# A change to a kernel

A Trainium2 kernel in raw Bass. Each change is traced through the code before it is run; then its result is given, and at the end why.

## The inputs

From the reference program:

~~~python
kernel_name = 'mk_adj_resnorm_d1_adj_r2_368dfd'
_drawn_inputs = setup_inputs
def setup_inputs(seed: int=0):
    np.random.seed(seed)
    _w = jnp.asarray
    def _rec_inputs():
        import jax
        import jax.numpy as jnp
        _gk = jax.random.key(seed)
        x = -0.0005963 + 1.001 * jax.random.normal(jax.random.fold_in(_gk, 1), (2048, 256), jnp.float32)
        _a = jax.random.bernoulli(jax.random.fold_in(_gk, 2), 0.0078125, (2048, 2048))
        _a = jnp.logical_or(_a, jnp.swapaxes(_a, -1, -2))
        _a = jnp.logical_or(_a, jnp.eye(2048, dtype=bool))
        _af = _a.astype(jnp.float32)
        adj = _af
        return (x, adj)
    x, adj = _rec_inputs()
    def _L0_gnn_setup():
        import jax, jax.numpy as jnp
        import numpy as np
        N = 3072
        D_IN = 256
        D_OUT = 256
        DENSITY = 0.005
        key = jax.random.key(seed)
        ks = jax.random.split(key, 12)
        x = jax.random.normal(ks[0], (N, D_IN), dtype=jnp.float32)
        adj_a = (jax.random.uniform(ks[1], (N, N)) < DENSITY).astype(jnp.float32)
        adj_b = (jax.random.uniform(ks[2], (N, N)) < DENSITY).astype(jnp.float32)
        W_sa = jax.random.normal(ks[3], (D_IN, D_OUT), dtype=jnp.float32) * (1.414 / np.sqrt(D_IN + D_OUT))
        a_sa = jax.random.normal(ks[4], (1, 2 * D_OUT), dtype=jnp.float32) * (1.414 / np.sqrt(1 + 2 * D_OUT))
        stdv = 1.0 / np.sqrt(D_OUT)
        W_gcnb = jax.random.uniform(ks[5], (D_IN, D_OUT), minval=-stdv, maxval=stdv, dtype=jnp.float32)
        b_gcnb = jax.random.uniform(ks[6], (D_OUT,), minval=-stdv, maxval=stdv, dtype=jnp.float32)
        s = 1.0 / np.sqrt(2 * D_IN)
        Wa = jax.random.uniform(ks[7], (1, 2 * D_IN), minval=-s, maxval=s, dtype=jnp.float32)
        ba = jax.random.uniform(ks[8], (1,), minval=-s, maxval=s, dtype=jnp.float32)
        Wb = jax.random.uniform(ks[9], (1, 2 * D_IN), minval=-s, maxval=s, dtype=jnp.float32)
        bb = jax.random.uniform(ks[10], (1,), minval=-s, maxval=s, dtype=jnp.float32)
        return {'x': x, 'adj_a': adj_a, 'adj_b': adj_b, 'W_sa': W_sa, 'a_sa': a_sa, 'W_gcnb': W_gcnb, 'b_gcnb': b_gcnb, 'Wa': Wa, 'ba': ba, 'Wb': Wb, 'bb': bb}
    _L0_gnn_all = _L0_gnn_setup()
    _L0_gnn_in = {k: v for k, v in _L0_gnn_all.items() if k in ('W_sa', 'a_sa', 'W_gcnb', 'b_gcnb', 'Wa', 'ba', 'Wb', 'bb')}
    del _L0_gnn_all
    return {'x': x, 'adj': adj, 'L0_gnn_W_sa': _L0_gnn_in['W_sa'], 'L0_gnn_a_sa': _L0_gnn_in['a_sa'], 'L0_gnn_W_gcnb': _L0_gnn_in['W_gcnb'], 'L0_gnn_b_gcnb': _L0_gnn_in['b_gcnb'], 'L0_gnn_Wa': _L0_gnn_in['Wa'], 'L0_gnn_ba': _L0_gnn_in['ba'], 'L0_gnn_Wb': _L0_gnn_in['Wb'], 'L0_gnn_bb': _L0_gnn_in['bb']}
def setup_inputs(seed=0):
    import zlib
    import numpy as np
    out = dict(_drawn_inputs(seed))
    spreads = {}
    factors = {'L0_gnn_a_sa': 5.401, 'L0_gnn_b_gcnb': 8.0, 'L0_gnn_Wa': 4.394}
    for name, (base, spread) in spreads.items():
        noise = np.random.default_rng([zlib.crc32(name.encode()), seed]).standard_normal(out[name].shape)
        drawn = base * np.exp(spread * noise) if base else spread * noise
        out[name] = jnp.asarray(drawn.astype(out[name].dtype))
    for name, factor in factors.items():
        out[name] = (out[name] * factor).astype(out[name].dtype)
    return out
~~~

## The kernel

This version passes the check below. Parts that the changes do not touch are left out, as marked.

~~~python
from contextlib import ExitStack
import math
import concourse.bass as bass
from concourse import mybir
F32 = mybir.dt.float32
F16 = mybir.dt.float16
BF16 = mybir.dt.bfloat16
ALU = mybir.AluOpType
ACT = mybir.ActivationFunctionType
AX = mybir.AxisListType
MAXABS = bass.bass_isa.ReduceOp.absmax
MAX = bass.bass_isa.ReduceOp.max
P = 128
N = 2048
D = 256
KT = D // P
JT = N // P
IB = 512
NB = N // IB
IT = IB // P
GJ = 4
NG = JT // GJ
RC = 2 * D + 4
HC = D + 1
G0 = D + 2
GC = D + 2
ST = 8
SF = 4
# ... lines 29 to 35 stand in the diff
BIG = 1e30
TINY = 1e-30
UNSCALE = 1.0 / (XTOP * XTOP * RDOWN)
def graph_layer(nc, xT, xrows, adjT, w_rhs, w_small, w_saT, a_cols, b_row, gate_bias, expo, out):
    with ExitStack() as ctx:
        def sb(name, shape, dt):
            return ctx.enter_context(nc.sbuf_tensor(name, shape, dt))
        def psum(name):
            return ctx.enter_context(nc.psum_tensor(name, [P, 512], F32))
        def sem(name):
            return ctx.enter_context(nc.semaphore(name))
        x_t = sb("x_t", [P, KT, N], F32)
        x_parts = sb("x_parts", [P, 2, KT * N], F16)
        x_hi, x_lo = x_parts[:, 0, :], x_parts[:, 1, :]
        w_f = sb("w_f", [P, KT, 2 * D], F32)
        w_hi = sb("w_hi", [P, KT, 2 * D], F16)
        w_lo = sb("w_lo", [P, KT, 2 * D], F16)
        w6 = sb("w6", [P, KT, 6], F32)
        wsat = sb("wsat", [P, KT, D], F32)
        acols = sb("acols", [P, KT, 2], F32)
        ones = sb("ones", [P, P], F32)
        vl_wide = sb("vl_wide", [P, KT, P], F32)
        peaks = sb("peaks", [P, NB + 2], F32)
# ... lines 59 to 61 left out
        scale = sb("scale", [P, 2], F32)
# ... lines 63 to 65 left out
        s6 = sb("s6", [P, JT, 6], F32)
# ... lines 67 to 70 left out
        expo_q = sb("expo_q", [P, 1], F32)
# ... lines 72 to 78 left out
        sl_wide = sb("sl_wide", [P, N], F32)
        adj = sb("adj", [P, NB * JT * IB], F16)
        miss = sb("miss", [P, 2, GJ * IB], BF16)
        relu_s = sb("relu_s", [P, SF, IB], F32)
        f_32 = sb("f_32", [P, SF, IB], F32)
        f_hi = sb("f_hi", [P, ST, IB], F16)
        f_lo = sb("f_lo", [P, ST, IB], F16)
        r_hi = sb("r_hi", [P, JT, RC], F16)
        r_lo = sb("r_lo", [P, JT, RC], F16)
        x_r = sb("x_r", [P, JT, D], F32)
        mix_a, mix_b, mix_c, th = (x_t[:, k, h * IT * D:(h + 1) * IT * D].rearrange("p (t d) -> p t d", t=IT)
                                   for k in range(KT) for h in range(2))
        late = x_parts[:].rearrange("p a b -> p (a b)").bitcast(F32)
        res = late[:, 0:IT * D].rearrange("p (t d) -> p t d", t=IT)
        att_s = late[:, IT * D:IT * (D + GC)].rearrange("p (t d) -> p t d", t=IT)
        gcn_s = late[:, IT * (D + GC):IT * (D + 2 * GC)].rearrange("p (t d) -> p t d", t=IT)
        z = sb("z", [P, IT, 2], F32)
        th_z = sb("th_z", [P, IT, 2], F32)
        gate = sb("gate", [P, IT, 2], F32)
        den = sb("den", [P, IT], F32)
        rden = sb("rden", [P, IT], F32)
        alpha = sb("alpha", [P, IT], F32)
        alpha2 = sb("alpha2", [P, IT], F32)
        beta = sb("beta", [P, IT], F32)
        stats = sb("stats", [P, IT, 6], F32)
        mean2 = sb("mean2", [P, IT], F32)
        spread = sb("spread", [P, IT], F32)
        diff = sb("diff", [P, IT], F32)
        diff2 = sb("diff2", [P, IT], F32)
        mean = sb("mean", [P, IT], F32)
        var_in = sb("var_in", [P, IT], F32)
# ... lines 110 to 115 stand in the diff
        w_loaded = sem("w_loaded")
        misc_loaded = sem("misc_loaded")
        x_loaded = [sem(f"x_loaded{c}") for c in range(NB)]
        peak_parts = sem("peak_parts")
        rows_loaded = sem("rows_loaded")
        adj_dma = [sem(f"adj_dma{i}") for i in range(4)]
        adj_ready = sem("adj_ready")
        ones_set = sem("ones_set")
        v_done = sem("v_done")
        v_copied = sem("v_copied")
        vl_set = sem("vl_set")
        s6_done = sem("s6_done")
        s6_copied = sem("s6_copied")
        sl_done = sem("sl_done")
        sl_copied = sem("sl_copied")
        peaks_done = sem("peaks_done")
        top_done = sem("top_done")
        dve_step = sem("dve_step")
        scale_set = sem("scale_set")
        nsr_top_done = sem("nsr_top_done")
        shift_done = sem("shift_done")
        expo_set = sem("expo_set")
        q_done = sem("q_done")
        wh_done = sem("wh_done")
        w_split = sem("w_split")
        xh_done = sem("xh_done")
        xl_done = sem("xl_done")
        r_done = sem("r_done")
        rh_done = sem("rh_done")
        rl_done = sem("rl_done")
        r_cols = sem("r_cols")
        miss_set = sem("miss_set")
        relu_done = sem("relu_done")
        f32_done = sem("f32_done")
        fh_done = sem("fh_done")
        fl_done = sem("fl_done")
        sums_done = sem("sums_done")
        unit_used = sem("unit_used")
        att_out = sem("att_out")
        gcn_out = sem("gcn_out")
        z_set = sem("z_set")
        thz_done = sem("thz_done")
        gate_set = sem("gate_set")
        mixa_done = sem("mixa_done")
        mixc_done = sem("mixc_done")
# ... lines 161 to 166 stand in the diff
        stats_done = sem("stats_done")
        res_out = sem("res_out")
        stored = sem("stored")
# ... lines 170 to 175 stand in the diff
            if it == IT - 1 and not isinstance(b, int):
                eng.wait_ge(unit_used, b * JT + JT)
            else:
                eng.wait_ge(sums_done, b * (IT - 1) + it + 1)
        @block.sync
        def _(sp):
            sp.dma_start(wsat[:], w_saT).then_inc(v_loaded, 16)
            sp.dma_start(acols[:], a_cols).then_inc(v_loaded, 16)
# ... lines 184 to 194 stand in the diff
                sp.dma_start(out[:, bass.ds(b * IT, IT), :],
                             x_r[:, bass.ds(b * IT, IT), :]).then_inc(stored, 16)
            for m in range(JT - IT, JT):
                sp.wait_ge(res_out, m + 1)
                sp.dma_start(out[:, m, :], x_r[:, m, :]).then_inc(stored, 16)
            sp.wait_ge(stored, (NB - 1 + IT) * 16)
        @block.gpsimd
        def _(pool):
            def load_adj(n):
                pool.dma_start(adj[:, n * GJ * IB:(n + 1) * GJ * IB],
                               adjT[:, n * GJ * IB:(n + 1) * GJ * IB]).then_inc(adj_dma[n % 4], 16)
            def landed(n):
                pool.wait_ge(adj_dma[n % 4], 16 * (n // 4 + 1))
                pool.sem_inc(adj_ready, 1)
            pool.wait_ge(x_loaded[NB - 1], 16)
            load_adj(0)
            pool.wait_ge(peaks_done, 1)
            nc.gpsimd.partition_all_reduce(top[:], peaks_w[:], P, MAXABS).then_inc(top_done, 1)
            load_adj(1)
            landed(0)
            pool.wait_ge(nsr_top_done, 1)
            nc.gpsimd.partition_all_reduce(shift[:], nsr_top[:], P, MAX).then_inc(shift_done, 1)
            load_adj(2)
            load_adj(3)
            for n in range(4, NB * NG):
                load_adj(n)
                landed(n - 3)
            for n in range(NB * NG - 3, NB * NG):
                landed(n)
            pool.wait_ge(misc_loaded, 16 * 3)
            with pool.Fori(0, NB - 1) as b:
                pool.wait_ge(var_set, b + 1)
                nc.gpsimd.tensor_tensor(rstd[:], var_eps[:], halfpow[:], ALU.pow).then_inc(rstd_done, 1)
            for it in range(IT):
                pool.wait_ge(var_set, NB + it)
                nc.gpsimd.tensor_tensor(rstd[:, it:it + 1], var_eps[:, it:it + 1], halfpow[:, it:it + 1],
# ... lines 231 to 262 stand in the diff
                                     scale=scale[:, 1:2]).then_inc(wh_done, 1)
# ... lines 264 to 292 stand in the diff
            def gated_bias(it, gates):
                act.wait_ge(gate_set, gates)
                nc.scalar.activation(mix_a[:, it, :], bg[:], ACT.Copy,
                                     scale=gate[:, it, 1:2]).then_inc(mixa_done, 1)
            def tanh_mix(b, it):
                act.wait_ge(mixc_done, b * IT + it + 1)
# ... lines 299 to 315 stand in the diff
                gated_bias(it, NB + it)
                tanh_mix(NB - 1, it)
        @block.vector
        def _(dve):
            chain = [0]
            def link(ins):
                chain[0] += 1
                ins.then_inc(dve_step, 1)
                dve.wait_ge(dve_step, chain[0])
            def missing(b, g):
                dve.wait_ge(adj_ready, b * NG + g + 1)
                nc.vector.tensor_scalar(miss[:, g % 2, :], adj[:, bass.ds((b * NG + g) * GJ * IB, GJ * IB)],
                                        0.0, BIG, ALU.is_equal, ALU.mult).then_inc(miss_set, 1)
            def masked_relu(n, b, jt):
                dve.wait_ge(miss_set, b * NG + jt // GJ + 1)
                if not isinstance(n, int) or n >= SF:
                    dve.wait_ge(f32_done, n - SF + 1)
                nc.vector.scalar_tensor_tensor(
# ... lines 334 to 351 stand in the diff
                    out=x_lo3[:, :, c * IB:(c + 1) * IB], in0=x_t[:, :, c * IB:(c + 1) * IB],
                    scalar=scale[:, 0:1], in1=x_hi3[:, :, c * IB:(c + 1) * IB],
                    op0=ALU.mult, op1=ALU.subtract).then_inc(xl_done, 1)
# ... lines 355 to 373 stand in the diff
            nc.vector.tensor_scalar(peaks_w[:], peaks_m[:], TINY, None, ALU.max).then_inc(peaks_done, 1)
            dve.wait_ge(top_done, 1)
            link(nc.vector.reciprocal(inv[:], top[:]))
            nc.vector.tensor_scalar(scale[:], inv[:], XTOP, None, ALU.mult).then_inc(scale_set, 1)
            nc.vector.tensor_scalar(unscale[:], top[:, 0:1], top[:, 1:2], UNSCALE, ALU.mult, ALU.mult)
            dve.wait_ge(scale_set, 1)
            link(nc.vector.tensor_scalar(rscale[:], scale[:, 0:1], scale[:, 1:2], RDOWN, ALU.mult, ALU.mult))
            for k in range(KT):
                dve.wait_ge(wh_done, k + 1)
                nc.vector.scalar_tensor_tensor(out=w_lo[:, k, :], in0=w_f[:, k, :], scalar=scale[:, 1:2],
                                               in1=w_hi[:, k, :], op0=ALU.mult,
                                               op1=ALU.subtract).then_inc(w_split, 1)
            x_low(0)
            dve.wait_ge(s6_copied, 1)
            link(nc.vector.tensor_scalar(nsr[:], s6[:, :, 5], -LEAK, None, ALU.mult))
            nc.vector.tensor_reduce(nsr_top[:], nsr[:], AX.X, ALU.max).then_inc(nsr_top_done, 1)
            link(nc.vector.tensor_scalar(u_f[:], s6[:, :, 0:2], rscale[:], None, ALU.mult))
            link(nc.vector.tensor_copy(r_hi[:, :, G0 + D:G0 + D + 2], u_f[:]))
            nc.vector.tensor_tensor(r_lo[:, :, G0 + D:G0 + D + 2], u_f[:], r_hi[:, :, G0 + D:G0 + D + 2],
                                    ALU.subtract).then_inc(r_cols, 1)
            dve.wait_ge(misc_loaded, 16 * 3)
            for c in range(2):
                nc.vector.tensor_scalar(zc[:, :, c], s6[:, :, 2 + c], zbias[:, c:c + 1], None, ALU.add)
            dve.wait_ge(shift_done, 1)
            nc.vector.tensor_scalar(expo_q[:], shift[:], -FSHIFT, None, ALU.add)
# ... lines 399 to 427 stand in the diff
                                               in1=zc[:, bass.ds(b * IT, IT), :], op0=ALU.mult,
                                               op1=ALU.add).then_inc(z_set, 1)
                dve.wait_ge(att_out, (b + 1) * IT + IT)
                block_link(b, 0, nc.vector.tensor_tensor(den[:], att_s[:, :, D], q[:, bass.ds(b * IT, IT)],
                                                         ALU.mult))
                block_link(b, 1, nc.vector.tensor_scalar(den[:], den[:], EPS_SUM, None, ALU.add))
                block_link(b, 2, nc.vector.reciprocal(rden[:], den[:]))
                block_link(b, 3, nc.vector.tensor_tensor(alpha[:], rden[:], q_un[:, bass.ds(b * IT, IT)],
                                                         ALU.mult))
            def gates_out(b):
                dve.wait_ge(thz_done, b + 1)
                nc.vector.tensor_scalar(gate[:], th_z[:], 0.5, 0.5, ALU.mult, ALU.add).then_inc(gate_set, 1)
                dve.wait_ge(gate_set, b + 1)
                nc.vector.tensor_scalar(beta[:], gate[:, :, 1], unscale[:], None, ALU.mult)
                block_link(b, 4, nc.vector.tensor_tensor(alpha2[:], alpha[:], gate[:, :, 0], ALU.mult))
            def mix(b, it, gcn_in, att_in):
                dve.wait_ge(mixa_done, b * IT + it + 1)
                nc.vector.scalar_tensor_tensor(out=mix_b[:, it, :], in0=gcn_in, scalar=beta[:, it:it + 1],
                                               in1=mix_a[:, it, :], op0=ALU.mult,
                                               op1=ALU.add).then_inc(mixb_done, 1)
                dve.wait_ge(mixb_done, b * IT + it + 1)
                nc.vector.scalar_tensor_tensor(out=mix_c[:, it, :], in0=att_in, scalar=alpha2[:, it:it + 1],
                                               in1=mix_b[:, it, :], op0=ALU.mult,
                                               op1=ALU.add).then_inc(mixc_done, 1)
            def residual(b, it):
                dve.wait_ge(th_done, b * IT + it + 1)
                nc.vector.scalar_tensor_tensor(out=res[:, it, :], in0=th[:, it, :], scalar=0.5,
                                               in1=x_r[:, bass.ds(b * IT + it, 1), :], op0=ALU.mult,
                                               op1=ALU.add).then_inc(res_done, 1)
                dve.wait_ge(res_done, b * IT + it + 1)
                nc.vector.bn_stats(stats[:, it, :], res[:, it, :]).then_inc(stats_done, 1)
            def variance(b):
                dve.wait_ge(stats_done, b * IT + IT)
                nc.vector.tensor_tensor(mean2[:], stats[:, :, 1], stats[:, :, 4], ALU.add)
                nc.vector.tensor_tensor(spread[:], stats[:, :, 2], stats[:, :, 5], ALU.add)
                block_link(b, 5, nc.vector.tensor_tensor(diff[:], stats[:, :, 1], stats[:, :, 4], ALU.subtract))
                nc.vector.tensor_scalar(mean[:], mean2[:], 0.5, None, ALU.mult)
                nc.vector.tensor_scalar(var_in[:], spread[:], 1.0 / D, EPS_VAR, ALU.mult, ALU.add)
# ... lines 466 to 498 stand in the diff
                wait_sums(dve, NB - 1, it)
                nc.vector.scalar_tensor_tensor(out=z[:, it, :], in0=gcn[it][:, D:D + 2], scalar=unscale[:],
                                               in1=zc[:, m, :], op0=ALU.mult, op1=ALU.add).then_inc(z_set, 1)
                link(nc.vector.tensor_scalar(den[:, one], att[it][:, D:D + 1], q[:, m:m + 1], EPS_SUM, ALU.mult,
                                             ALU.add))
                link(nc.vector.reciprocal(rden[:, one], den[:, one]))
                dve.wait_ge(thz_done, NB + it)
                nc.vector.tensor_scalar(gate[:, it, :], th_z[:, it, :], 0.5, 0.5, ALU.mult,
                                        ALU.add).then_inc(gate_set, 1)
                dve.wait_ge(gate_set, NB + it)
                nc.vector.tensor_scalar(beta[:, one], gate[:, it, 1:2], unscale[:], None, ALU.mult)
                link(nc.vector.tensor_scalar(alpha2[:, one], rden[:, one], q_un[:, m:m + 1], gate[:, it, 0:1],
                                             ALU.mult, ALU.mult))
            def finish(it):
                m, one = (NB - 1) * IT + it, slice(it, it + 1)
                residual(NB - 1, it)
                dve.wait_ge(stats_done, m + 1)
                link(nc.vector.bn_aggr(mv[:, it, :], stats[:, it, :]))
                nc.vector.tensor_scalar(var_eps[:, one], mv[:, it, 1:2], EPS_VAR, None,
                                        ALU.add).then_inc(var_set, 1)
                dve.wait_ge(rstd_done, NB + it)
                nc.vector.tensor_scalar(x_r[:, m, :], res[:, it, :], mv[:, it, 0:1], rstd[:, one], ALU.subtract,
                                        ALU.mult).then_inc(res_out, 1)
            for it in range(IT):
                gates_of(it)
                mix(NB - 1, it, gcn[it][:, 0:D], att[it][:, 0:D])
                finish(it)
        @block.tensor
        def _(pe):
            pe.wait_ge(v_loaded, 16 * 3)
            for k in range(KT):
                for dk in range(KT):
# ... lines 531 to 567 stand in the diff
            last = NB - 1
            def adj_part(b, jt, it):
                a = adj[:, bass.ds((b * JT + jt) * IB + it * P, P)]
                if jt == 0:
                    pe.wait_ge(gcn_out, b * IT + it + 1)
                nc.tensor.matmul(gcn[it][:, 0:GC], a, r_hi[:, jt, G0:RC], start=(jt == 0), stop=False,
                                 skip_group_check=True)
                nc.tensor.matmul(gcn[it][:, 0:GC], a, r_lo[:, jt, G0:RC], start=False, stop=(jt == JT - 1),
                                 skip_group_check=True)
            def high_part(b, jt, it):
                f = f_hi[:, jt % ST, it * P:(it + 1) * P]
                if jt == 0:
                    pe.wait_ge(att_out, b * IT + it + 1)
                nc.tensor.matmul(att[it][:, 0:HC], f, r_hi[:, jt, 0:HC], start=(jt == 0), stop=False,
                                 skip_group_check=True)
                nc.tensor.matmul(att[it][:, 0:D], f, r_lo[:, jt, 0:D], start=False, stop=False,
                                 skip_group_check=True)
            def low_part(b, jt, it):
                ins = nc.tensor.matmul(att[it][:, 0:HC], f_lo[:, jt % ST, it * P:(it + 1) * P],
                                       r_hi[:, jt, 0:HC], start=False, stop=(jt == JT - 1),
                                       skip_group_check=True)
                if jt == JT - 1 and (it < IT - 1 or b is last):
# ... lines 590 to 613 stand in the diff
            with pe.Fori(0, NB - 1) as b:
                for jt in range(JT):
                    unit(b, jt).then_inc(unit_used, 1)
            for jt in range(JT - ST):
                unit(last, jt).then_inc(unit_used, 1)
            pe.wait_ge(adj_ready, NB * NG)
            for it in range(IT):
# ... lines 621 to 630 stand in the diff
    import numpy as np
    import concourse.bacc as bacc
    from concourse.bass_utils import run_bass_kernel_spmd
    x, adj = np.asarray(x), np.asarray(adj)
    w_sa, w_g = np.asarray(L0_gnn_W_sa), np.asarray(L0_gnn_W_gcnb)
    a_sa, wa, wb = np.asarray(L0_gnn_a_sa)[0], np.asarray(L0_gnn_Wa)[0], np.asarray(L0_gnn_Wb)[0]
    def rows(m):
        return np.ascontiguousarray(m.reshape(-1, P, m.shape[-1]).transpose(1, 0, 2))
    arrays = {
        "in_xT": rows(np.ascontiguousarray(x.T)),
        "in_xrows": rows(x),
        "in_adjT": np.ascontiguousarray(
            adj.T.reshape(JT, P, NB, IB).transpose(1, 2, 0, 3).reshape(P, NB * JT * IB)),
        "in_w": rows(np.concatenate([w_sa, w_g], axis=1)),
        "in_w_small": rows(np.stack([wa[:D], wb[:D], wa[D:], wb[D:]], axis=1)),
        "in_w_saT": rows(np.ascontiguousarray(w_sa.T)),
        "in_a_cols": rows(np.stack([a_sa[:D], a_sa[D:]], axis=1)),
        "in_b_row": np.ascontiguousarray(np.asarray(L0_gnn_b_gcnb)),
        "in_gate_bias": np.concatenate([np.asarray(L0_gnn_ba), np.asarray(L0_gnn_bb)]),
        "in_exponent": np.full((IT,), -0.5, np.float32),
    }
    nc = bacc.Bacc("TRN2", target_bir_lowering=False, num_devices=1)
# ... lines 653 to 659 left out
~~~

## The check

Each version is built for the chip and then run in the instruction-level simulator with its race detector on. The run must end, and the outputs must be finite and agree with the reference within bounds. A version can fail by a data race, a semaphore race, a deadlock, NaN or inf, wrong values, a read of memory that it has not written, or a refusal by the build. The simulator fills memory that was never written with NaN and refuses most reads of bytes that still belong to an earlier tile. The race detector takes semaphore waits and drains, with what follows from them, as order. Queue order serves between TensorE's matmuls and transposes, except in the row-tile case below; on another engine it does not order a compute instruction's write after an earlier compute instruction's read, whatever the distance. It also counts as data races, when nothing orders them, two engines on one PSUM bank and 32-partition quadrant, reads included; two matmuls from different row tiles of one tiling mode into one bank and quadrant; and two Pool instructions in which different Q7 cores both read or both write the same 16 partitions, the cores being counted from each operand's start partition. A wait on an engine's compute instruction covers its earlier compute instructions. Most reads of SBUF or PSUM bytes last written under another tensor's name are refused, padding included.

## Change 1, to the kernel above

~~~diff
--- before.py
+++ after.py
@@ -29,7 +29,7 @@
 LEAK = 0.01
 EPS_SUM = 1e-5
 EPS_VAR = 1e-5
-PRE = 4
+PRE = 2
 FSHIFT = 14 * math.log(2.0)
 XTOP = 2.0 ** 14
 RDOWN = 2.0 ** -21
@@ -110,6 +110,7 @@
         mv = sb("mv", [P, IT, 2], F32)
         var_eps = sb("var_eps", [P, IT], F32)
         rstd = sb("rstd", [P, IT], F32)
+        nmr = sb("nmr", [P, IT], F32)
         att = [psum(f"att{i}") for i in range(IT)]
         gcn = [psum(f"gcn{i}") for i in range(IT)]
         v_loaded = sem("v_loaded")
@@ -161,6 +162,7 @@
         th_done = sem("th_done")
         var_set = sem("var_set")
         rstd_done = sem("rstd_done")
+        norm_set = sem("norm_set")
         half_added = sem("half_added")
         mixb_done = sem("mixb_done")
         res_done = sem("res_done")
@@ -170,6 +172,9 @@
         block = ctx.enter_context(nc.Block())
         x_hi3 = x_hi.rearrange("p (k i) -> p k i", k=KT)
         x_lo3 = x_lo.rearrange("p (k i) -> p k i", k=KT)
+        r_banks = [*att, *gcn[2:]]
+        def r_bank(t):
+            return r_banks[t % len(r_banks)][:].rearrange("p (h d) -> p h d", h=2)
         def halves(r, t):
             return r[:, t, 0:2 * G0].rearrange("p (h d) -> p h d", h=2)[:, :, 0:D]
         def wait_sums(eng, b, it):
@@ -184,11 +189,12 @@
             sp.dma_start(w6[:, :, 0:4], w_small).then_inc(v_loaded, 16)
             for c in range(NB):
                 sp.dma_start(x_t[:, :, c * IB:(c + 1) * IB], xT[:, :, c * IB:(c + 1) * IB]).then_inc(x_loaded[c], 16)
-            sp.dma_start(w_f[:], w_rhs).then_inc(w_loaded, 16)
+                if c == 1:
+                    sp.dma_start(w_f[:], w_rhs).then_inc(w_loaded, 16)
             sp.dma_start(zbias[:], gate_bias.partition_broadcast(P)).then_inc(misc_loaded, 16)
             sp.dma_start(bg[:], b_row.partition_broadcast(P)).then_inc(misc_loaded, 16)
             sp.dma_start(halfpow[:], expo.partition_broadcast(P)).then_inc(misc_loaded, 16)
-            sp.wait_ge(adj_ready, 1)
+            sp.wait_ge(adj_ready, NG)
             sp.dma_start(x_r[:], xrows).then_inc(rows_loaded, 16)
             with sp.Fori(0, NB - 1) as b:
                 sp.wait_ge(res_out, b * IT + IT)
@@ -231,32 +237,34 @@
                                         ALU.pow).then_inc(rstd_done, 1)
         @block.scalar
         def _(act):
-            def exp_f(n, jt):
-                act.wait_ge(relu_done, n + 1)
-                if not isinstance(n, int) or n >= SF:
-                    act.wait_ge(fl_done, n - SF + 1)
+            def exp_f(p, h, jt):
+                act.wait_ge(relu_done, 2 * p + h + 1)
+                if h == 0 and (not isinstance(p, int) or 2 * p >= SF):
+                    act.wait_ge(fl_done, p - SF // 2 + 1)
                 nc.scalar.activation(f_32[:, jt % SF, :], relu_s[:, jt % SF, :], ACT.Exp,
                                      bias=expo_f[:, jt:jt + 1], scale=-(1.0 - LEAK)).then_inc(f32_done, 1)
-            def cast_f(n, jt):
-                act.wait_ge(f32_done, n + 1)
-                if not isinstance(n, int) or n >= ST:
-                    act.wait_ge(unit_used, n - ST + 1)
-                nc.scalar.copy(f_hi[:, jt % ST, :], f_32[:, jt % SF, :]).then_inc(fh_done, 1)
-            def step(n, jt):
-                exp_f(n, jt)
-                if not isinstance(n, int) or n >= 1:
-                    cast_f(n - 1, (jt - 1) % JT)
+            def cast_f(p, jt):
+                act.wait_ge(f32_done, 2 * p + 2)
+                if not isinstance(p, int) or 2 * p >= ST:
+                    act.wait_ge(unit_used, 2 * p - ST + 2)
+                nc.scalar.copy(f_hi[:, jt % ST:jt % ST + 2, :], f_32[:, jt % SF:jt % SF + 2, :])\
+                  .then_inc(fh_done, 1)
+            def pair(p, jt):
+                exp_f(p, 0, jt)
+                exp_f(p, 1, jt + 1)
+                if not isinstance(p, int) or p >= 1:
+                    cast_f(p - 1, (jt - 2) % JT)
             def sl_copy(c):
                 act.wait_ge(sl_done, c + 1)
-                nc.scalar.copy(sl_wide[:, c * IB:(c + 1) * IB], att[c][:]).then_inc(sl_copied, 1)
+                nc.scalar.copy(sl_wide[:, c * IB:(c + 1) * IB], gcn[0][:]).then_inc(sl_copied, 1)
             def x_high(c):
                 nc.scalar.activation(x_hi3[:, :, c * IB:(c + 1) * IB], x_t[:, :, c * IB:(c + 1) * IB], ACT.Copy,
                                      scale=scale[:, 0:1]).then_inc(xh_done, 1)
             act.wait_ge(v_done, 1)
             nc.scalar.copy(w6[:, :, 4:6], gcn[0][:, 0:2 * KT].rearrange("p (k c) -> p k c", k=KT))\
               .then_inc(v_copied, 1)
-            for c in range(NB - 1):
-                sl_copy(c)
+            sl_copy(0)
+            sl_copy(1)
             act.wait_ge(scale_set, 1)
             for k in range(KT):
                 nc.scalar.activation(w_hi[:, k, :], w_f[:, k, :], ACT.Copy,
@@ -264,29 +272,36 @@
             x_high(0)
             act.wait_ge(s6_done, 1)
             nc.scalar.copy(s6[:], gcn[1][:, 0:JT * 6]).then_inc(s6_copied, 1)
-            sl_copy(NB - 1)
             x_high(1)
-            act.wait_ge(expo_set, 1)
-            nc.scalar.activation(q[:], s6[:, :, 4], ACT.Exp, bias=expo_q[:], scale=-LEAK).then_inc(q_done, 1)
             for t in range(JT):
                 act.wait_ge(r_done, t + 1)
-                nc.scalar.activation(halves(r_hi, t), att[t % IT][:].rearrange("p (h d) -> p h d", h=2),
-                                     ACT.Copy, scale=RDOWN).then_inc(rh_done, 1)
-                if t == 0 or t == IT:
+                nc.scalar.activation(halves(r_hi, t), r_bank(t), ACT.Copy, scale=RDOWN).then_inc(rh_done, 1)
+                if t == 0:
+                    act.wait_ge(expo_set, 1)
+                    nc.scalar.activation(q[:], s6[:, :, 4], ACT.Exp, bias=expo_q[:], scale=-LEAK).then_inc(q_done, 1)
+                if t == 1 or t == 1 + IT:
                     x_high(2 + t // IT)
-                if t % IT == IT - 1:
-                    step(t // IT, t // IT)
-            for n in range(PRE, JT):
-                step(n, n)
-                if n % IT == 1:
-                    g = n // IT - 1
+                if t == IT or t == 2 * IT:
+                    sl_copy(1 + t // IT)
+                if t == JT - 4:
+                    pair(0, 0)
+            for p in range(PRE // 2, JT // 2):
+                pair(p, 2 * p)
+                if p <= IT:
+                    g = p - PRE // 2
                     act.wait_ge(rows_loaded, 16)
                     nc.scalar.activation(x_r[:, g * IT:(g + 1) * IT, :], x_r[:, g * IT:(g + 1) * IT, :],
                                          ACT.Copy, bias=0.5).then_inc(half_added, 1)
-            def att_copy(b):
+            def sums_copy(b):
                 for it in range(IT):
                     wait_sums(act, b, it)
+                    nc.scalar.copy(gcn_s[:, it, :], gcn[it][:, 0:GC]).then_inc(gcn_out, 1)
                     nc.scalar.copy(att_s[:, it, 0:HC], att[it][:, 0:HC]).then_inc(att_out, 1)
+            def normalise(b):
+                act.wait_ge(norm_set, b + 1)
+                for it in range(IT):
+                    nc.scalar.activation(x_r[:, bass.ds(b * IT + it, 1), :], res[:, it, :], ACT.Identity,
+                                         scale=rstd[:, it:it + 1], bias=nmr[:, it:it + 1]).then_inc(res_out, 1)
             def tanh_gates(b):
                 act.wait_ge(z_set, b + 1)
                 nc.scalar.activation(th_z[:], z[:], ACT.Tanh, scale=0.5).then_inc(thz_done, 1)
@@ -299,17 +314,26 @@
                 nc.scalar.activation(th[:, it, :], mix_c[:, it, :], ACT.Tanh, scale=0.5).then_inc(th_done, 1)
             act.wait_ge(misc_loaded, 16 * 3)
             with act.Fori(1, NB) as b:
-                for u in range(JT):
-                    step(b * JT + u, u)
-                    if u == 3:
-                        att_copy(b - 1)
-                    if u == 4:
+                for h in range(JT // 2):
+                    pair(b * (JT // 2) + h, 2 * h)
+                    if h == 2:
+                        sums_copy(b - 1)
+                    if h == 3:
                         tanh_gates(b - 1)
-                    if u >= 6 and u % 2 == 0 and (u - 6) // 2 < IT:
-                        gated_bias((u - 6) // 2, b)
-                    if u >= 7 and u % 2 == 1 and (u - 7) // 2 < IT:
-                        tanh_mix(b - 1, (u - 7) // 2)
-            cast_f(NB * JT - 1, JT - 1)
+                        gated_bias(0, b)
+                        gated_bias(1, b)
+                    if h == 4:
+                        gated_bias(2, b)
+                        gated_bias(3, b)
+                        tanh_mix(b - 1, 0)
+                    if h == 5:
+                        tanh_mix(b - 1, 1)
+                        tanh_mix(b - 1, 2)
+                    if h == 6:
+                        tanh_mix(b - 1, 3)
+                    if h == 7:
+                        normalise(b - 1)
+            cast_f(NB * JT // 2 - 1, JT - 2)
             for it in range(IT):
                 act.wait_ge(z_set, NB + it)
                 nc.scalar.activation(th_z[:, it, :], z[:, it, :], ACT.Tanh, scale=0.5).then_inc(thz_done, 1)
@@ -334,18 +358,19 @@
                     out=relu_s[:, jt % SF, :], in0=sl_wide[:, bass.ds(b * IB, IB)], scalar=s6[:, jt, 5:6],
                     in1=miss[:, (jt // GJ) % 2, (jt % GJ) * IB:(jt % GJ + 1) * IB],
                     op0=ALU.add, op1=ALU.max).then_inc(relu_done, 1)
-            def low_part(n, jt):
-                dve.wait_ge(fh_done, n + 1)
-                if not isinstance(n, int) or n >= ST:
-                    dve.wait_ge(unit_used, n - ST + 1)
-                nc.vector.tensor_tensor(f_lo[:, jt % ST, :], f_32[:, jt % SF, :], f_hi[:, jt % ST, :],
-                                        ALU.subtract).then_inc(fl_done, 1)
-            def step(n, b, jt):
+            def low_part(p, jt):
+                dve.wait_ge(fh_done, p + 1)
+                if not isinstance(p, int) or 2 * p >= ST:
+                    dve.wait_ge(unit_used, 2 * p - ST + 2)
+                nc.vector.tensor_tensor(f_lo[:, jt % ST:jt % ST + 2, :], f_32[:, jt % SF:jt % SF + 2, :],
+                                        f_hi[:, jt % ST:jt % ST + 2, :], ALU.subtract).then_inc(fl_done, 1)
+            def pair(p, b, jt):
                 if jt % GJ == 0:
                     missing(b, jt // GJ)
-                masked_relu(n, b, jt)
-                if not isinstance(n, int) or n >= 2:
-                    low_part(n - 2, (jt - 2) % JT)
+                masked_relu(2 * p, b, jt)
+                masked_relu(2 * p + 1, b, jt + 1)
+                if not isinstance(p, int) or p >= 1:
+                    low_part(p - 1, (jt - 2) % JT)
             def x_low(c):
                 dve.wait_ge(xh_done, c + 1)
                 nc.vector.scalar_tensor_tensor(
@@ -355,19 +380,21 @@
             nc.vector.memset(ones[:], 1.0).then_inc(ones_set, 1)
             nc.vector.memset(r_hi[:, :, D:D + 2], 1.0).then_inc(r_cols, 1)
             dve.wait_ge(ones_set, 1)
-            dve.wait_ge(v_copied, 1)
-            for k in range(KT):
-                nc.vector.tensor_scalar(vl_wide[:, k, :], ones[:], w6[:, k, 4:5], None,
-                                        ALU.mult).then_inc(vl_set, 1)
             for c in range(NB):
                 dve.wait_ge(x_loaded[c], 16)
                 nc.vector.tensor_reduce(peaks[:, c:c + 1], x_t[:, :, c * IB:(c + 1) * IB], AX.XY, ALU.max,
                                         apply_absolute_value=True).then_inc(peak_parts, 1)
-            nc.vector.tensor_reduce(peaks[:, NB + 1:NB + 2], w6[:, :, 0:2], AX.XY, ALU.max,
-                                    apply_absolute_value=True).then_inc(peak_parts, 1)
-            dve.wait_ge(w_loaded, 16)
-            nc.vector.tensor_reduce(peaks[:, NB:NB + 1], w_f[:], AX.XY, ALU.max,
-                                    apply_absolute_value=True).then_inc(peak_parts, 1)
+                if c == 0:
+                    dve.wait_ge(v_copied, 1)
+                    for k in range(KT):
+                        nc.vector.tensor_scalar(vl_wide[:, k, :], ones[:], w6[:, k, 4:5], None,
+                                                ALU.mult).then_inc(vl_set, 1)
+                    nc.vector.tensor_reduce(peaks[:, NB + 1:NB + 2], w6[:, :, 0:2], AX.XY, ALU.max,
+                                            apply_absolute_value=True).then_inc(peak_parts, 1)
+                if c == 1:
+                    dve.wait_ge(w_loaded, 16)
+                    nc.vector.tensor_reduce(peaks[:, NB:NB + 1], w_f[:], AX.XY, ALU.max,
+                                            apply_absolute_value=True).then_inc(peak_parts, 1)
             dve.wait_ge(peak_parts, NB + 2)
             nc.vector.tensor_reduce(peaks_m[:, 0:1], peaks[:, 0:NB], AX.X, ALU.max)
             link(nc.vector.tensor_reduce(peaks_m[:, 1:2], peaks[:, NB:NB + 2], AX.X, ALU.max))
@@ -399,29 +426,25 @@
             nc.vector.tensor_scalar(expo_f[:], nsr[:], shift[:], FSHIFT, ALU.subtract, ALU.add)\
               .then_inc(expo_set, 1)
             x_low(1)
-            dve.wait_ge(sl_copied, NB)
+            dve.wait_ge(sl_copied, 1)
             for t in range(JT):
                 dve.wait_ge(rh_done, t + 1)
                 nc.vector.scalar_tensor_tensor(
-                    out=halves(r_lo, t), in0=att[t % IT][:].rearrange("p (h d) -> p h d", h=2), scalar=RDOWN,
+                    out=halves(r_lo, t), in0=r_bank(t), scalar=RDOWN,
                     in1=halves(r_hi, t), op0=ALU.mult, op1=ALU.subtract).then_inc(rl_done, 1)
-                if t == 1 or t == 1 + IT:
+                if t == 2 or t == 2 + IT:
                     x_low(2 + t // IT)
-                if t % IT == IT - 1:
-                    step(t // IT, 0, t // IT)
+                if t == JT - 5:
+                    pair(0, 0, 0)
             dve.wait_ge(q_done, 1)
             nc.vector.tensor_scalar(q_un[:], q[:], unscale[:], None, ALU.mult)
-            for n in range(PRE, JT):
-                step(n, 0, n)
+            for p in range(PRE // 2, JT // 2):
+                pair(p, 0, 2 * p)
             base = chain[0]
-            LINKS = 8
+            LINKS = 7
             def block_link(b, k, ins):
                 ins.then_inc(dve_step, 1)
                 dve.wait_ge(dve_step, base + b * LINKS + k + 1)
-            def gcn_copy(b):
-                for it in range(IT):
-                    wait_sums(dve, b, it)
-                    nc.vector.tensor_copy(gcn_s[:, it, :], gcn[it][:, 0:GC]).then_inc(gcn_out, 1)
             def gates_in(b):
                 dve.wait_ge(gcn_out, (b + 1) * IT + IT)
                 nc.vector.scalar_tensor_tensor(out=z[:], in0=gcn_s[:, :, D:D + 2], scalar=unscale[:],
@@ -466,33 +489,26 @@
                 block_link(b, 6, nc.vector.tensor_tensor(diff2[:], diff[:], diff[:], ALU.mult))
                 nc.vector.scalar_tensor_tensor(out=var_eps[:], in0=diff2[:], scalar=0.25, in1=var_in[:],
                                                op0=ALU.mult, op1=ALU.add).then_inc(var_set, 1)
-            def normalise(b):
+            def norm_bias(b):
                 dve.wait_ge(rstd_done, b + 1)
-                for it in range(IT):
-                    nc.vector.tensor_scalar(x_r[:, bass.ds(b * IT + it, 1), :], res[:, it, :],
-                                            mean[:, it:it + 1], rstd[:, it:it + 1], ALU.subtract,
-                                            ALU.mult).then_inc(res_out, 1)
-            dve.wait_ge(half_added, IT - 1)
+                nc.vector.scalar_tensor_tensor(out=nmr[:], in0=mean[:], scalar=-1.0, in1=rstd[:], op0=ALU.mult,
+                                               op1=ALU.mult).then_inc(norm_set, 1)
+            dve.wait_ge(half_added, IT)
+            dve.wait_ge(sl_copied, NB)
             with dve.Fori(1, NB) as b:
-                for u in range(JT):
-                    step(b * JT + u, b, u)
-                    if u == 3:
-                        gcn_copy(b - 1)
+                for h in range(JT // 2):
+                    pair(b * (JT // 2) + h, b, 2 * h)
+                    if h == 3:
                         gates_in(b - 1)
-                    if u == 5:
                         gates_out(b - 1)
-                    if u >= 7 and u % 2 == 1 and (u - 7) // 2 < IT:
-                        it = (u - 7) // 2
+                    for it in {4: (0,), 5: (1, 2), 6: (3,)}.get(h, ()):
                         mix(b - 1, it, gcn_s[:, it, 0:D], att_s[:, it, 0:D])
-                    if u >= 8 and u % 2 == 0 and (u - 8) // 2 < IT:
-                        residual(b - 1, (u - 8) // 2)
-                    if u == JT - 2:
+                    for it in {5: (0,), 6: (1, 2), 7: (3,)}.get(h, ()):
+                        residual(b - 1, it)
+                    if h == 7:
                         variance(b - 1)
-                    if u == JT - 1:
-                        block_link(b - 1, 7, nc.vector.tensor_copy(mean2[:], mean[:]))
-                        normalise(b - 1)
-            low_part(NB * JT - 2, JT - 2)
-            low_part(NB * JT - 1, JT - 1)
+                        norm_bias(b - 1)
+            low_part(NB * JT // 2 - 1, JT - 2)
             chain[0] = base + (NB - 1) * LINKS
             def gates_of(it):
                 m, one = (NB - 1) * IT + it, slice(it, it + 1)
@@ -531,37 +547,47 @@
                     ins = nc.tensor.matmul(gcn[0][:, 2 * k:2 * k + 2], wsat[:, dk, k * P:(k + 1) * P],
                                            acols[:, dk, :], start=(dk == 0), stop=(dk == KT - 1))
             ins.then_inc(v_done, 1)
-            for c in range(NB):
-                pe.wait_ge(x_loaded[c], 16)
-                if c == 0:
-                    pe.wait_ge(v_copied, 1)
+            def small_columns(c):
                 for t in range(c * IT, (c + 1) * IT):
                     for k in range(KT):
                         ins = nc.tensor.matmul(gcn[1][:, 6 * t:6 * t + 6], x_t[:, k, t * P:(t + 1) * P],
                                                w6[:, k, :], start=(k == 0), stop=(k == KT - 1))
-                if c == NB - 1:
-                    ins.then_inc(s6_done, 1)
-                if c == 0:
-                    pe.wait_ge(vl_set, KT)
+                return ins
+            def sl_rows(c):
+                if c:
+                    pe.wait_ge(sl_copied, c)
                 for k in range(KT):
-                    ins = nc.tensor.matmul(att[c][:], vl_wide[:, k, :], x_t[:, k, c * IB:(c + 1) * IB],
+                    ins = nc.tensor.matmul(gcn[0][:], vl_wide[:, k, :], x_t[:, k, c * IB:(c + 1) * IB],
                                            start=(k == 0), stop=(k == KT - 1))
                 ins.then_inc(sl_done, 1)
+            pe.wait_ge(x_loaded[0], 16)
+            pe.wait_ge(v_copied, 1)
+            small_columns(0)
+            pe.wait_ge(vl_set, KT)
+            sl_rows(0)
+            pe.wait_ge(x_loaded[1], 16)
+            small_columns(1)
+            sl_rows(1)
+            for c in range(2, NB):
+                pe.wait_ge(x_loaded[c], 16)
+                ins = small_columns(c)
+            ins.then_inc(s6_done, 1)
             pe.wait_ge(w_split, KT)
             for t in range(JT):
-                if t < IT:
-                    pe.wait_ge(sl_copied, t + 1)
-                else:
-                    pe.wait_ge(rl_done, t - IT + 1)
+                if t >= len(r_banks):
+                    pe.wait_ge(rl_done, t - len(r_banks) + 1)
                 pe.wait_ge(xl_done, t // IT + 1)
                 for k in range(KT):
                     xs = slice(k * N + t * P, k * N + (t + 1) * P)
                     for i, (xx, ww) in enumerate(((x_hi, w_hi), (x_hi, w_lo), (x_lo, w_hi))):
-                        ins = nc.tensor.matmul(att[t % IT][:], xx[:, xs], ww[:, k, :],
+                        ins = nc.tensor.matmul(r_banks[t % len(r_banks)][:], xx[:, xs], ww[:, k, :],
                                                start=(k == 0 and i == 0), stop=(k == KT - 1 and i == 2))
                 ins.then_inc(r_done, 1)
+                if t == IT - 1 or t == 2 * IT - 1:
+                    sl_rows(2 + t // IT)
             pe.wait_ge(r_cols, 2)
             pe.wait_ge(s6_copied, 1)
+            pe.wait_ge(sl_copied, NB)
             pe.wait_ge(rl_done, JT)
             pe.sem_inc(gcn_out, IT)
             pe.sem_inc(att_out, IT)
@@ -590,24 +616,23 @@
                     ins.then_inc(sums_done, 1)
                 return ins
             def unit(b, jt):
-                n = b * JT + jt
                 if jt % GJ == 0:
                     pe.wait_ge(adj_ready, b * NG + jt // GJ + 1)
                 if jt in (0, JT - 1):
                     for it in range(IT):
                         adj_part(b, jt, it)
                         if it == 0:
-                            pe.wait_ge(fh_done, n + 1)
-                            pe.wait_ge(fl_done, n + 1)
+                            pe.wait_ge(fh_done, b * (JT // 2) + jt // 2 + 1)
+                            pe.wait_ge(fl_done, b * (JT // 2) + jt // 2 + 1)
                         high_part(b, jt, it)
                         ins = low_part(b, jt, it)
                 else:
                     for it in range(IT):
                         adj_part(b, jt, it)
-                    pe.wait_ge(fh_done, n + 1)
+                    pe.wait_ge(fh_done, b * (JT // 2) + jt // 2 + 1)
                     for it in range(IT):
                         high_part(b, jt, it)
-                    pe.wait_ge(fl_done, n + 1)
+                    pe.wait_ge(fl_done, b * (JT // 2) + jt // 2 + 1)
                     for it in range(IT):
                         ins = low_part(b, jt, it)
                 return ins
@@ -621,10 +646,10 @@
                 for jt in range(JT - ST, JT):
                     adj_part(last, jt, it)
                     if it == 0:
-                        pe.wait_ge(fh_done, last * JT + jt + 1)
+                        pe.wait_ge(fh_done, (last * JT + jt) // 2 + 1)
                     high_part(last, jt, it)
                     if it == 0:
-                        pe.wait_ge(fl_done, last * JT + jt + 1)
+                        pe.wait_ge(fl_done, (last * JT + jt) // 2 + 1)
                     low_part(last, jt, it)
 def kernel(x, adj, L0_gnn_W_sa, L0_gnn_a_sa, L0_gnn_W_gcnb, L0_gnn_b_gcnb, L0_gnn_Wa, L0_gnn_ba, L0_gnn_Wb,
            L0_gnn_bb):
~~~

### Trace

1. The diff, in order.
   - `PRE` goes 4→2.
   - New tensor `nmr` (16 bytes per partition) and new semaphore `norm_set`.
   - `r_banks` = att0-3, gcn2, gcn3.
   - SP: `w_f` is loaded after x chunk 1; the `x_r` load waits `adj_ready` ≥ 4.
   - ACT: exp per tile, cast per pair. `sl_copy` reads `gcn[0]` and is spread out. `q` moves to t=0, x_high to t=1 and 5, `half_added` to four groups. `sums_copy` takes both banks, `normalise` moves here, and the Fori schedule is by pairs.
   - DVE: paired `low_part`, `vl_set` and peaks inside the chunk loop, `LINKS` 8→7, `norm_bias`, a new schedule.
   - PE: `small_columns`, `sl_rows` into `gcn[0]`, six rotating banks, pair-count waits.

2. Space. Main tensors per partition: `x_t`, `x_parts`, `x_r` 49152; `w_f`, `w_hi`, `w_lo` 8192; `wsat` 2048; `ones`, `vl_wide`, `w6`, `acols` 1600; `sl_wide` 8192; `adj` 65536; `miss`, `relu_s`, `f_32`, `f_hi`, `f_lo` 40960; `r_hi`, `r_lo` 33024. That is 208704. With `bg` at 1024, `s6` at 384 and roughly 1.3 KB of small tiles it comes to about 211.4 KB, against 212992 (the 208 KiB the Trainium skill's SBUF page gives as usable). Some declarations are left out, but 16 bytes fit the remaining margin.

3. Opening on PE, bank `gcn[0]`. v goes there, ACT copies it (`v_copied`), and PE waits for that. `sl_rows(0)` waits `vl_set` ≥ 2, which DVE sets at c=0 after `v_copied`. `sl_rows(c)` for c≥1 has `pe.wait_ge(sl_copied, c)`. Does ACT supply the counts without a cycle? Copies 0 and 1 precede `scale_set`, copy 2 is at t=4 and copy 3 at t=8. PE emits rows 2 after t=3 (needs 2, present) and rows 3 after t=7 (needs 3, from ACT's t=4, which needs `r_done` 5 and `sl_done` 3). No cycle. Bank `gcn[1]` is read under `s6_done`, and PE rewrites it only past `s6_copied`.

4. Peaks. `peak_parts` still receives four chunk increments plus two, and `wait_ge(peak_parts, NB + 2)` asks for 6. `w6[:, :, 0:2]` is read after `v_copied`, which follows PE's wait on `v_loaded`; `w_f` after `w_loaded`. The moved reads are covered.

5. r loop, six banks. At t=6 PE waits `rl_done` ≥ 1, at t=15 ≥ 10: DVE has read tile t−6, itself after `rh_done`, so ACT's read is also over. Does xl keep up? `x_low(2)` runs at DVE t=2 after `x_high(2)` at ACT t=1; PE needs it at t=8. `x_low(3)` at t=6 follows `x_high(3)` at t=5; needed at t=12. ACT at t=0 waits `expo_set`, which DVE reaches with no `rh_done` wait before it. `x_low(1)` follows `x_high(1)`, already issued. ACT's `pair(0, 0)` at t=12 waits `relu_done` ≥ 2, from DVE's t=11. It closes without a stall. The final `sl_copied` ≥ 4, `s6_copied` and `rl_done` ≥ 16 guard all eight banks before the sums start.

6. Pair slots. exp at h=0 waits `fl_done` ≥ p−1, so pair p−2 has freed its two `f_32` slots; p=2 needs 1, p=31 needs 30. h=1 follows on the same queue after that wait. `masked_relu(n)` waits `f32_done` ≥ n−3. `cast_f(p)` waits `unit_used` ≥ 2p−6: p=4 needs 2 (units 0, 1), p=31 needs 56. PE increments 48 in the Fori plus 8, exactly 56. Slices start at 0, 2, 4, 6 of 8 and 0, 2 of 4, and the wrap (0−2)%16=14 gives 6 and 2: in bounds. DVE's read of `f_hi` by an older pair is covered because `cast_f(p-1)` follows exp p's `fl_done` ≥ p−1.

7. `miss` reuse within DVE: group g overwrites the slot of g−2, last read by relu 4g−5. By then relu 4g−1 has waited `f32_done` ≥ 4g−4, and exp 4g−5 waited that relu. This is real order rather than queue order.

8. PE pair counts: at b=1, jt=0 the wait is 8+0+1=9, so pair 8 is cast; at jt=15 it is 16. The tail uses (48+15)//2+1=32, and ACT's final `cast_f(31)` and DVE's `low_part(31)` provide 32.

9. Fori deadlock check, block b. The last pair of block b−1 is cast and split at h=0, so PE can finish unit 16b−1 and ACT's `sums_copy` at h=2 proceeds. It releases `gcn_out`, `att_out`. DVE h=3 does `gates_in`; ACT h=3 does tanh, then DVE `gates_out`, then gated bias 0, 1. DVE h=4 mixes 0, which ACT's `tanh_mix` 0 needs; h=5 mixes 1, 2 and takes residual 0 (th ready at ACT h=4); h=6 mixes 3 and takes residuals 1, 2; h=7 residual 3, variance, `norm_bias`; ACT h=7 waits `norm_set`. Each cross wait points at an earlier or already reachable instruction.

10. Races in the moved work. ACT now writes `gcn_s`; the former reader is DVE's mix of the previous block, and ACT's `tanh_mix` 3 waited its `mixc_done`. `nmr`, `rstd` and `res` are read by ACT's `normalise(b)`; DVE rewrites `res` after `th_done` of the next block, a later ACT instruction, and `nmr` later still. Pool rewrites `rstd` after the `var_set` that follows. `mean` is written before the `var_set` instruction and read after `rstd_done`, so dropping link 7 loses nothing. Links 0-6 match `LINKS = 7`.

11. `res_out` now has two sources. Could DVE's `finish(0)` increment before ACT's twelfth? `gates_of(0)` waits `thz_done` ≥ 4, an ACT instruction issued after `normalise(2)`, so all twelve precede. SP's 4, 8, 12, then 13 to 16 are unambiguous. `gcn_out` likewise starts with PE's 4 and only then ACT, behind `sums_done`.

12. Values. `half_added` runs at p=1..4 for g=0..3, and DVE waits 4. Before, the last group got no 0.5 at a printed line, yet a constant per row drops out of the normalisation. ACT `Identity` with scale `rstd` and bias −mean·`rstd` is the same affine; the Trainium skill's ScalarE page allows per-partition scale and bias. `sl_wide` block 0 needs `sl_copied` ≥ 1; later blocks wait for 4 before DVE's Fori.

13. Weighing: no step left a fault standing. The riskiest new access is ACT's read of `nmr`/`res` in `normalise` with `res_out` shared between engines, closed by `act.wait_ge(norm_set, b + 1)` and `dve.wait_ge(thz_done, NB + it)`. The forecast is a pass; what doubt remains lies in the lines left out.

Verdict before the run: it passes the check (chance of passing: 85 in 100).

### Result

The version passed the check.

## Why change 1 passed

A near version deadlocked:

~~~text
DeadlockException: Deadlock detected!
simulate(): machine quiescent with 30 timeline(s) still parked — deadlock:
  core 0 I-157: parked on SemWait { wait: SyncWait { sync_type: semaphore, id: 153, ant_name: Some("var_set"), wait_mode: sem_ge_reg, wait_value: None, wait_reg: Some("Pool_tmp_154") }, receive_overhead_ns: 35 }
  core 0 I-2105: parked on SemWait { wait: SyncWait { sync_type: semaphore, id: 141, ant_name: Some("fh_done"), wait_mode: sem_ge_reg, wait_value: None, wait_reg: Some("PE_tmp_2102") }, receive_overhead_ns: 29 }
[cut]
~~~

From that version to this one:

~~~diff
--- before.py
+++ after.py
@@ -288,5 +288,5 @@
             for p in range(PRE // 2, JT // 2):
                 pair(p, 2 * p)
-                if p < IT:
+                if p <= IT:
                     g = p - PRE // 2
                     act.wait_ge(rows_loaded, 16)
~~~

The easiest place to break was the count on `half_added`. DVE now waits `dve.wait_ge(half_added, IT)`, that is 4, before its Fori, where the old kernel waited `IT - 1`, 3, and ACT issued 3 (n = 5, 9, 13).

With `PRE = 2` the new ACT loop runs p = 1 to 7, and `if p <= IT:` admits p = 1, 2, 3, 4, so g = 0 to 3: four increments, and all four row groups of `x_r` get their 0.5.

The near version has `if p < IT:`, three increments (p = 1, 2, 3). The differing line leaves DVE one short, so it likely never enters its Fori. Then no relu of block 1 is issued, and ACT's `exp_f` at the start of its Fori stops before `cast_f` of pair 7. PE in block 0 waits at jt = 14 for an eighth `fh_done`, and Pool waits for a first `var_set`. The message shows exactly those two semaphores parked; the DVE wait itself is not in the printed part.

The deciding rule comes from the code: a `wait_ge` needs increments that add up to at least its threshold.

On a chip. No chip run of this version is shown, and a pass in the simulator leaves that open.

The trace in hindsight. The forecast was right. Step 12 decided it: `half_added` "runs at p=1..4 for g=0..3, and DVE waits 4", which is the count that the near version misses by one. Step 13 named `normalise` and the shared `res_out` as the riskiest place; the near version's run shows a thinner margin at `half_added`. Step 2 rested partly on left-out declarations (`bg`, the small tiles), and the successful build settles that doubt. The pass also settles, for the simulator, the cross waits of step 9 and the orders of steps 10 and 11.

To carry over. When a loop's start, stride or guard changes together with the threshold of a semaphore that it feeds, list the trips that meet the guard and compare what they add with the waiting engine's threshold.
